# Unrolling the global-attention head loop on four engines and reading the value tiles in place

A Trainium2 kernel in raw Bass, reviewed for correctness before it was run.

## The reference

~~~python
import numpy as np
import jax
import jax.numpy as jnp
def _softmax(x, axis=-1):
    return jax.nn.softmax(x, axis=axis)
def _gelu(x):
    return jax.nn.gelu(x, approximate=True)
def _silu(x):
    return jax.nn.silu(x)
def _sigmoid(x):
    return jax.nn.sigmoid(x)
def _layernorm(x, axis=-1, eps=1e-05):
    m = jnp.mean(x, axis=axis, keepdims=True)
    v = jnp.var(x, axis=axis, keepdims=True)
    return (x - m) / jnp.sqrt(v + eps)
def _scatter_add(tgt, idx, src, axis=0):
    return tgt.at[idx].add(src)
def _segment_sum(src, seg, n):
    return jax.ops.segment_sum(src, seg, n)
kernel_name = 'mk_conv_seq_d2_conv_nchw256_r4_0afe26'
def setup_inputs(seed: int=0):
    np.random.seed(seed)
    _w = jnp.asarray
    def _rec_inputs():
        import jax
        import jax.numpy as jnp
        _gk = jax.random.key(seed)
        x = -0.0003957 + 1 * jax.random.normal(jax.random.fold_in(_gk, 1), (16, 64, 56, 56), jnp.float32)
        return x
    x = _rec_inputs()
    def _L0_conv_setup():
        import jax, jax.numpy as jnp
        import numpy as np
        B, C, RES, WS, HEADS, GROUPS, MLP_DIM = (16, 64, 56, 7, 8, 16, 256)
        HEAD_DIM = C // HEADS
        N = WS * WS
        def _rel_index(ws):
            coords = np.stack(np.meshgrid(np.arange(ws), np.arange(ws), indexing='ij'), 0).reshape(2, -1)
            rel = (coords[:, :, None] - coords[:, None, :]).transpose(1, 2, 0) + ws - 1
            return jnp.asarray(rel[..., 0] * (2 * ws - 1) + rel[..., 1], jnp.int32)
        def _group_norm(x, w, b, groups, eps=1e-05):
            bn, c, h, ww = x.shape
            xg = x.reshape(bn, groups, c // groups, h, ww)
            m = xg.mean((2, 3, 4), keepdims=True)
            v = xg.var((2, 3, 4), keepdims=True)
            xg = (xg - m) * jax.lax.rsqrt(v + eps)
            return xg.reshape(bn, c, h, ww) * w[None, :, None, None] + b[None, :, None, None]
        def _window_cosine_attn(x, qkv_w, qkv_b, logit_scale, bias_table, rel_index, proj_w, proj_b):
            bn, c, hh, ww = x.shape
            nh, nw = (hh // WS, ww // WS)
            xw = x.reshape(bn, c, nh, WS, nw, WS).transpose(0, 2, 4, 3, 5, 1).reshape(bn * nh * nw, N, c)
            qkv = xw @ qkv_w.T + qkv_b
            qkv = qkv.reshape(-1, N, 3, HEADS, HEAD_DIM).transpose(2, 0, 3, 1, 4)
            q, k, v = (qkv[0], qkv[1], qkv[2])
            qn = q / jnp.clip(jnp.linalg.norm(q, axis=-1, keepdims=True), 1e-12)
            kn = k / jnp.clip(jnp.linalg.norm(k, axis=-1, keepdims=True), 1e-12)
            scale = jnp.exp(jnp.minimum(logit_scale, jnp.log(100.0)))[None, :, None, None]
            attn = jnp.einsum('bhnd,bhmd->bhnm', qn, kn) * scale
            bias = bias_table[rel_index].transpose(2, 0, 1)
            attn = jax.nn.softmax(attn + bias[None], axis=-1)
            out = jnp.einsum('bhnm,bhmd->bhnd', attn, v)
            out = out.transpose(0, 2, 1, 3).reshape(-1, N, c) @ proj_w.T + proj_b
            out = out.reshape(bn, nh, nw, WS, WS, c).transpose(0, 5, 1, 3, 2, 4).reshape(bn, c, hh, ww)
            return out
        key = jax.random.key(seed)
        ks = jax.random.split(key, 8)
        s = 0.02
        return {'x': jax.random.normal(ks[0], (B, C, RES, RES), jnp.float32), 'qkv_w': jax.random.normal(ks[1], (3 * C, C), jnp.float32) * s, 'qkv_b': jnp.zeros((3 * C,), jnp.float32), 'logit_scale': jnp.full((HEADS,), np.log(10.0), jnp.float32), 'bias_table': jax.random.normal(ks[2], ((2 * WS - 1) ** 2, HEADS), jnp.float32) * s, 'rel_index': _rel_index(WS), 'proj_w': jax.random.normal(ks[3], (C, C), jnp.float32) * s, 'proj_b': jnp.zeros((C,), jnp.float32), 'gn1_w': jnp.ones((C,), jnp.float32), 'gn1_b': jnp.zeros((C,), jnp.float32), 'gn2_w': jnp.ones((C,), jnp.float32), 'gn2_b': jnp.zeros((C,), jnp.float32), 'mlp_gn_w': jnp.ones((C,), jnp.float32), 'mlp_gn_b': jnp.zeros((C,), jnp.float32), 'mlp_w1': jax.random.normal(ks[4], (MLP_DIM, C), jnp.float32) * s, 'mlp_b1': jnp.zeros((MLP_DIM,), jnp.float32), 'mlp_w2': jax.random.normal(ks[5], (C, MLP_DIM), jnp.float32) * s, 'mlp_b2': jnp.zeros((C,), jnp.float32)}
    _L0_conv_all = _L0_conv_setup()
    _L0_conv_in = {k: v for k, v in _L0_conv_all.items() if k in ('qkv_w', 'qkv_b', 'logit_scale', 'bias_table', 'rel_index', 'proj_w', 'proj_b', 'gn1_w', 'gn1_b', 'gn2_w', 'gn2_b', 'mlp_gn_w', 'mlp_gn_b', 'mlp_w1', 'mlp_b1', 'mlp_w2', 'mlp_b2')}
    del _L0_conv_all
    def _L1_conv_setup():
        import jax, jax.numpy as jnp
        import numpy as np
        HEADS = 4
        key = jax.random.key(seed)
        k1, k2, k3 = jax.random.split(key, 3)
        b, c, h, w = (4, 64, 16, 16)
        x = jax.random.normal(k1, (b, c, h, w), dtype=jnp.float32)
        w_qkv = jax.random.normal(k2, (3 * c, c), dtype=jnp.float32) * c ** (-0.5)
        w_proj = jax.random.normal(k3, (c, c), dtype=jnp.float32) * c ** (-0.5)
        return {'x': x, 'w_qkv': w_qkv, 'w_proj': w_proj}
    _L1_conv_all = _L1_conv_setup()
    _L1_conv_in = {k: v for k, v in _L1_conv_all.items() if k in ('w_qkv', 'w_proj')}
    del _L1_conv_all
    return {'x': x, 'L0_conv_qkv_w': _L0_conv_in['qkv_w'], 'L0_conv_qkv_b': _L0_conv_in['qkv_b'], 'L0_conv_logit_scale': _L0_conv_in['logit_scale'], 'L0_conv_bias_table': _L0_conv_in['bias_table'], 'L0_conv_rel_index': _L0_conv_in['rel_index'], 'L0_conv_proj_w': _L0_conv_in['proj_w'], 'L0_conv_proj_b': _L0_conv_in['proj_b'], 'L0_conv_gn1_w': _L0_conv_in['gn1_w'], 'L0_conv_gn1_b': _L0_conv_in['gn1_b'], 'L0_conv_gn2_w': _L0_conv_in['gn2_w'], 'L0_conv_gn2_b': _L0_conv_in['gn2_b'], 'L0_conv_mlp_gn_w': _L0_conv_in['mlp_gn_w'], 'L0_conv_mlp_gn_b': _L0_conv_in['mlp_gn_b'], 'L0_conv_mlp_w1': _L0_conv_in['mlp_w1'], 'L0_conv_mlp_b1': _L0_conv_in['mlp_b1'], 'L0_conv_mlp_w2': _L0_conv_in['mlp_w2'], 'L0_conv_mlp_b2': _L0_conv_in['mlp_b2'], 'L1_conv_w_qkv': _L1_conv_in['w_qkv'], 'L1_conv_w_proj': _L1_conv_in['w_proj']}
def reference(x, L0_conv_qkv_w, L0_conv_qkv_b, L0_conv_logit_scale, L0_conv_bias_table, L0_conv_rel_index, L0_conv_proj_w, L0_conv_proj_b, L0_conv_gn1_w, L0_conv_gn1_b, L0_conv_gn2_w, L0_conv_gn2_b, L0_conv_mlp_gn_w, L0_conv_mlp_gn_b, L0_conv_mlp_w1, L0_conv_mlp_b1, L0_conv_mlp_w2, L0_conv_mlp_b2, L1_conv_w_qkv, L1_conv_w_proj):
    import jax
    import jax.numpy as jnp
    def _L0_conv_ref(x, qkv_w, qkv_b, logit_scale, bias_table, rel_index, proj_w, proj_b, gn1_w, gn1_b, gn2_w, gn2_b, mlp_gn_w, mlp_gn_b, mlp_w1, mlp_b1, mlp_w2, mlp_b2):
        import jax, jax.numpy as jnp
        import numpy as np
        B, C, RES, WS, HEADS, GROUPS, MLP_DIM = (16, 64, 56, 7, 8, 16, 256)
        HEAD_DIM = C // HEADS
        N = WS * WS
        def _rel_index(ws):
            coords = np.stack(np.meshgrid(np.arange(ws), np.arange(ws), indexing='ij'), 0).reshape(2, -1)
            rel = (coords[:, :, None] - coords[:, None, :]).transpose(1, 2, 0) + ws - 1
            return jnp.asarray(rel[..., 0] * (2 * ws - 1) + rel[..., 1], jnp.int32)
        def _group_norm(x, w, b, groups, eps=1e-05):
            bn, c, h, ww = x.shape
            xg = x.reshape(bn, groups, c // groups, h, ww)
            m = xg.mean((2, 3, 4), keepdims=True)
            v = xg.var((2, 3, 4), keepdims=True)
            xg = (xg - m) * jax.lax.rsqrt(v + eps)
            return xg.reshape(bn, c, h, ww) * w[None, :, None, None] + b[None, :, None, None]
        def _window_cosine_attn(x, qkv_w, qkv_b, logit_scale, bias_table, rel_index, proj_w, proj_b):
            bn, c, hh, ww = x.shape
            nh, nw = (hh // WS, ww // WS)
            xw = x.reshape(bn, c, nh, WS, nw, WS).transpose(0, 2, 4, 3, 5, 1).reshape(bn * nh * nw, N, c)
            qkv = xw @ qkv_w.T + qkv_b
            qkv = qkv.reshape(-1, N, 3, HEADS, HEAD_DIM).transpose(2, 0, 3, 1, 4)
            q, k, v = (qkv[0], qkv[1], qkv[2])
            qn = q / jnp.clip(jnp.linalg.norm(q, axis=-1, keepdims=True), 1e-12)
            kn = k / jnp.clip(jnp.linalg.norm(k, axis=-1, keepdims=True), 1e-12)
            scale = jnp.exp(jnp.minimum(logit_scale, jnp.log(100.0)))[None, :, None, None]
            attn = jnp.einsum('bhnd,bhmd->bhnm', qn, kn) * scale
            bias = bias_table[rel_index].transpose(2, 0, 1)
            attn = jax.nn.softmax(attn + bias[None], axis=-1)
            out = jnp.einsum('bhnm,bhmd->bhnd', attn, v)
            out = out.transpose(0, 2, 1, 3).reshape(-1, N, c) @ proj_w.T + proj_b
            out = out.reshape(bn, nh, nw, WS, WS, c).transpose(0, 5, 1, 3, 2, 4).reshape(bn, c, hh, ww)
            return out
        h = _window_cosine_attn(x, qkv_w, qkv_b, logit_scale, bias_table, rel_index, proj_w, proj_b)
        h = jax.nn.relu(_group_norm(x + h, gn1_w, gn1_b, GROUPS))
        m = _group_norm(h, mlp_gn_w, mlp_gn_b, GROUPS)
        m = jax.nn.relu(jnp.einsum('bchw,ec->behw', m, mlp_w1) + mlp_b1[None, :, None, None])
        m = jnp.einsum('behw,ce->bchw', m, mlp_w2) + mlp_b2[None, :, None, None]
        z = jax.nn.relu(_group_norm(h + m, gn2_w, gn2_b, GROUPS))
        return z
    def _L1_conv_ref(x, w_qkv, w_proj):
        import jax, jax.numpy as jnp
        import numpy as np
        HEADS = 4
        b, c, h, w = x.shape
        heads = HEADS
        d = c // heads
        scale = d ** (-0.5)
        n = h * w
        qkv = jnp.einsum('oc,bchw->bohw', w_qkv, x)
        q, k, v = jnp.split(qkv.reshape(b, 3 * c, n), 3, axis=1)
        q = q.reshape(b, heads, d, n)
        k = k.reshape(b, heads, d, n)
        v = v.reshape(b, heads, d, n)
        attn = jax.nn.softmax(jnp.einsum('bhdn,bhdm->bhnm', q, k) * scale, axis=-1)
        out = jnp.einsum('bhnm,bhdm->bhdn', attn, v).reshape(b, c, h, w)
        return jnp.einsum('oc,bchw->bohw', w_proj, out) + x
    def _gn(v, G=32, eps=1e-05):
        B_, C_, H_, W_ = v.shape
        g = v.reshape(B_, G, C_ // G, H_, W_)
        m = jnp.mean(g, axis=(2, 3, 4), keepdims=True)
        s = jnp.var(g, axis=(2, 3, 4), keepdims=True)
        return ((g - m) / jnp.sqrt(s + eps)).reshape(v.shape)
    def _ln_c(v, eps=1e-06):
        m = jnp.mean(v, axis=1, keepdims=True)
        s = jnp.var(v, axis=1, keepdims=True)
        return (v - m) / jnp.sqrt(s + eps)
    def _ln_t(v, eps=1e-05):
        m = jnp.mean(v, axis=-1, keepdims=True)
        s = jnp.var(v, axis=-1, keepdims=True)
        return (v - m) / jnp.sqrt(s + eps)
    def _to_tokens(v):
        B_, C_, H_, W_ = v.shape
        return v.reshape(B_, C_, H_ * W_).transpose(0, 2, 1)
    def _from_tokens(t, like):
        B_, C_, H_, W_ = like.shape
        return t.transpose(0, 2, 1).reshape(B_, C_, H_, W_)
    x = _L0_conv_ref(x, L0_conv_qkv_w, L0_conv_qkv_b, L0_conv_logit_scale, L0_conv_bias_table, L0_conv_rel_index, L0_conv_proj_w, L0_conv_proj_b, L0_conv_gn1_w, L0_conv_gn1_b, L0_conv_gn2_w, L0_conv_gn2_b, L0_conv_mlp_gn_w, L0_conv_mlp_gn_b, L0_conv_mlp_w1, L0_conv_mlp_b1, L0_conv_mlp_w2, L0_conv_mlp_b2)
    x = _L1_conv_ref(x, L1_conv_w_qkv, L1_conv_w_proj)
    return x
_drawn_inputs = setup_inputs
def setup_inputs(seed=0):
    import zlib
    import numpy as np
    out = dict(_drawn_inputs(seed))
    spreads = {'L0_conv_qkv_b': (0.0, 0.363),
     'L0_conv_logit_scale': (2.3025851249694824, 0.6),
     'L0_conv_proj_b': (0.0, 0.1),
     'L0_conv_gn1_w': (1.0, 0.2),
     'L0_conv_gn1_b': (0.0, 0.1),
     'L0_conv_gn2_w': (1.0, 0.2),
     'L0_conv_gn2_b': (0.0, 0.1),
     'L0_conv_mlp_gn_w': (1.0, 0.6),
     'L0_conv_mlp_gn_b': (0.0, 2.0),
     'L0_conv_mlp_b1': (0.0, 0.38),
     'L0_conv_mlp_b2': (0.0, 0.1)}
    factors = {'L0_conv_qkv_w': 3.373, 'L0_conv_bias_table': 64.0}
    for name, (base, spread) in spreads.items():
        noise = np.random.default_rng([zlib.crc32(name.encode()), seed]).standard_normal(out[name].shape)
        drawn = base * np.exp(spread * noise) if base else spread * noise
        out[name] = jnp.asarray(drawn.astype(out[name].dtype))
    for name, factor in factors.items():
        out[name] = (out[name] * factor).astype(out[name].dtype)
    return out
~~~

## The kernel before

This version passed the check below.

Parts that the change does not touch are left out, as marked.

~~~python
import concourse.bass as bass
from concourse import mybir
from contextlib import ExitStack
IMAGES, CH, RES, WIN = 16, 64, 56, 7
TOKENS = RES * RES
NWIN = (RES // WIN) ** 2
WTOK = WIN * WIN
GROUPS = RES // WIN
GTOK = TOKENS // GROUPS
H0, D0 = 8, 8
H1, D1 = 4, 16
HID = 256
TABLE = (2 * WIN - 1) ** 2
TILES = -(-TOKENS // 128)
PADTOK = TILES * 128
PAIR = 2 * GTOK
PIECES = 6
STACK = PIECES * D1
SHIFT = 3
MAX_HALF = 112
EXP_UNITS = 2 * TILES * 2
MAX_UNITS = TILES * GROUPS
LN100 = 4.605170185988092
def attention_mlp_kernel(nc, x, qkv0, qkv0_b, logit_scale, table, rel_index, proj0, proj0_b, gn1_w, gn1_b,
                         gn2_w, gn2_b, gnm_w, gnm_b, w1, b1, w2, b2, qkv1, proj1,
                         ident, head_sum, group_mean, head_mask, rows, out, scratch_bias, scratch_att, scratch_den,
                         scratch_rden):
    f32, bf16, i32 = mybir.dt.float32, mybir.dt.bfloat16, mybir.dt.int32
    ALU, ACT, AX = mybir.AluOpType, mybir.ActivationFunctionType, mybir.AxisListType
    ctx = ExitStack()
    with ctx:
        def sb(name, shape, dt=f32):
            return ctx.enter_context(nc.sbuf_tensor(name, shape, dt))
        def sem(name):
            return ctx.enter_context(nc.semaphore(name))
# ... lines 36 to 59 left out
        x_in = sb("x_in", [CH, TOKENS])
        x_w = sb("x_w", [CH, PADTOK])
        T2 = sb("T2", [128, TOKENS])
        T3 = sb("T3", [128, TOKENS])
        T4 = sb("T4", [128, PADTOK])
        z_w = sb("z_w", [CH, PADTOK])
        kmask = sb("kmask", [CH, 2, H0, GTOK])
        SP_ = sb("SPx", [128, 4, PAIR])
        PV_ = sb("PVx", [128, 2, 4, 512])
        VB = sb("VB", [2 * WTOK, 2, 8, 4, 32])
        piece_l = sb("piece_l", [128, TOKENS], bf16)
        pieces = [T2[:, :].bitcast(bf16)[:, 0:TOKENS], T2[:, :].bitcast(bf16)[:, TOKENS:2 * TOKENS], piece_l[:, :]]
        QS = sb("QS", [128, H1, PADTOK], bf16)
        KS = sb("KS", [128, H1, PADTOK], bf16)
        small = sb("small", [128, 256])
        nmt = sb("nmt", [3 * TILES, 128], bf16)
        nmp = sb("nmp", [128, 3, TILES], bf16)
        o_st = T2[:, 0:2 * GTOK].rearrange("p (a n) -> p a n", a=2)
        Sb = SP_[:, :, :].rearrange("p a n -> p (a n)").rearrange("p (b c n) -> p b c n", b=2, c=4)
        Sb = SP_[:, :, :].rearrange("p (b c) n -> p b (c n)", b=2)
        hid = SP_[:, :, :]
        E = SP_[:, :, :]
        PT = PV_
        v_all = PV_[:, :, :, :].rearrange("p a b n -> p (a b n)")[:, 0:H1 * TILES * 32]
        v_all = v_all.rearrange("p (h t c) -> p h t c", h=H1, t=TILES)
        v_all_flat = PV_[:, :, :, :].rearrange("p a b n -> p (a b n)")
        QF = QS[:, :, :].rearrange("p h n -> p (h n)")
        KF = KS[:, :, :].rearrange("p h n -> p (h n)")
        x_tw = sb("x_tw", [CH, 2, 8, 2, WTOK])
        v_h = v_all_flat[:, H1 * TILES * 32:(H1 + 1) * TILES * 32].rearrange("p (t c) -> p t c", c=32)
        nmx, den, rden = small[:, 0:32], small[:, 32:64], small[:, 64:96]
        stats = small[0:CH, 96:144].rearrange("p (c s) -> p c s", c=8)
        mv, gd, ge, gt, gp, gA, gB = (small[0:CH, 144 + 4 * i:146 + 4 * i] for i in range(7))
        mxp = small[:, 0:MAX_UNITS]
        nm = small[:, 200:225]
        nr = small[:, 225:250]
        dcomp = small[:, 0:98]
        rdcomp = small[:, 98:196]
        PS = ctx.enter_context(nc.psum_tensor("PS", [128, 8, 512], f32))
        s_w, s_k = sem("weights_loaded"), sem("scale_loaded")
        s_i0, s_i1, s_i2, s_i3, s_i4, s_i5, s_i6 = (sem(f"setup{i}") for i in range(7))
        s_bd, s_bl = sem("bias_stored"), sem("bias_loaded")
        s_setup = sem("setup_chain")
        s_xin, s_xw, s_x2 = sem("x_loaded"), sem("x_by_windows"), sem("x_twice")
        s_qk, s_sq, s_ssq, s_max, s_root, s_qn = (sem(n) for n in (
            "qk_product", "qk_squares", "head_sums", "sums_bounded", "roots", "qk_normalised"))
        s_km = [sem("kmask_even"), sem("kmask_odd")]
        s_S, s_add, s_sub, s_exp0, s_P, s_V, s_vb = (sem(n) for n in (
            "win_scores", "win_biased", "win_shifted", "win_exps", "win_probs", "win_v", "win_v_blocks"))
        s_T, s_PT, s_PV, s_at, s_pr, s_h1 = (sem(n) for n in (
# ... lines 110 to 112 left out
        s_h, s_mi, s_m1, s_hid, s_m2, s_h2, s_z = (sem(n) for n in (
            "h_ready", "mlp_in", "mlp1", "hidden", "mlp2", "residual2", "z_ready"))
        s_gqk, s_ph, s_r, s_pm, s_pl, s_gv, s_va, s_ones = (sem(n) for n in (
            "gqk", "piece_h", "rest", "piece_m", "piece_l", "gv", "v_all_ready", "ones_set"))
        s_st = [sem(f"stacks_loaded{h}") for h in range(H1)]
        s_mx, s_mu, s_nm, s_nt, s_nc, s_sh = (sem(n) for n in (
            "max_scores", "max_taken", "max_pieces", "max_transposed", "max_copied", "shift_loaded"))
        s_vh, s_gs, s_ex, s_gpv, s_o, s_od = (sem(n) for n in (
            "v_head", "scores", "exps", "pv_done", "out_copied", "out_stored"))
        s_al, s_dl, s_dr, s_ds, s_rl, s_ao, s_fp, s_fin, s_out = (sem(n) for n in (
# ... lines 123 to 125 left out
        CD = 64
# ... lines 127 to 131 left out
        NLOAD = 32
        @block.sync
        def _(sp):
# ... lines 135 to 176 left out
            with sp.Fori(0, IMAGES) as b:
                sp.wait_ge(s_xw, b * 8 + 8)
                sp.dma_start(x_in[:], x[bass.ds((b + 1) % IMAGES, 1), :, :].rearrange("o c n -> (o c) n"))\
                  .then_inc(s_xin, 16)
                for g in range(GROUPS):
                    sp.wait_ge(s_qn, b * 4 + g // 2 + 1)
                    if g >= 2:
                        sp.wait_ge(s_S, b * 8 + g - 1)
                    for h in range(H0):
                        sp.dma_start(kmask[D0 * h:D0 * h + D0, g % 2, h, :],
                                     T4[CH + D0 * h:CH + D0 * h + D0, g * GTOK:(g + 1) * GTOK])\
                          .then_inc(s_km[g % 2], 16)
                sp.wait_ge(s_pl, b * 4 + 4)
                sp.wait_ge(s_pm, b * 4 + 4)
                for h in range(H1):
                    for dst, base, order in ((QS, 0, (0, 0, 1, 1, 0, 2)), (KS, CH, (0, 1, 0, 1, 2, 0))):
                        for j, pc in enumerate(order):
                            sp.dma_start(dst[D1 * j:D1 * j + D1, h, 0:TOKENS],
                                         pieces[pc][base + D1 * h:base + D1 * h + D1, :]).then_inc(s_st[h], 16)
                def shift_rows(h):
                    sp.wait_ge(s_nc, b * H1 + h + 1)
                    for pc in range(3):
                        sp.dma_start(QF[STACK + pc:STACK + pc + 1, bass.ds(h * PADTOK, PADTOK)]
                                     .rearrange("p (t n) -> p t n", n=128),
                                     nmt[TILES * pc:TILES * pc + TILES, :]).then_inc(s_sh, 16)
                def store_half(h, half):
                    hd = b * H1 + h
                    sp.wait_ge(s_o, hd * 2 + half + 1)
                    for j in range(4):
                        c0 = (4 * half + j) * GTOK
                        sp.dma_start(scratch_att[bass.ds(h * D1, D1), c0:c0 + GTOK],
                                     o_st[32 * j:32 * j + D1, half, :]).then_inc(s_od, 16)
                        sp.dma_start(scratch_den[bass.ds(h, 1), c0:c0 + GTOK],
                                     o_st[32 * j + D1:32 * j + D1 + 1, half, :]).then_inc(s_od, 16)
                    wait_apart(sp, s_od, hd * 256 + (half + 1) * 128)
                shift_rows(0)
                with sp.Fori(0, H1 - 1) as h:
                    store_half(h, 0)
                    shift_rows(h + 1)
                    store_half(h, 1)
                store_half(H1 - 1, 0)
                store_half(H1 - 1, 1)
                sp.dma_start(dcomp, scratch_den.rearrange("h (a n) -> (h a) n", a=32)).then_inc(s_dl, 16)
                sp.dma_start(T4[0:CH, 0:TOKENS], scratch_att).then_inc(s_al, 16)
                sp.wait_ge(s_dr, b + 1)
                sp.dma_start(scratch_rden.rearrange("h (a n) -> (h a) n", a=32), rdcomp).then_inc(s_ds, 16)
                sp.wait_ge(s_ds, b * 16 + 16)
                for h in range(H1):
                    sp.dma_start(T3[D1 * h:D1 * h + D1, 0:TOKENS], scratch_rden[h, :].partition_broadcast(D1))\
                      .then_inc(s_rl, 16)
                sp.wait_ge(s_fin, b * 8 + 9)
                sp.dma_start(out[bass.ds(b, 1), :, :].rearrange("o c n -> (o c) n"), T2[0:CH, :]).then_inc(s_out, 16)
            sp.wait_ge(s_out, 16 * IMAGES + 16)
        @block.gpsimd
        def _(pl):
            nc.gpsimd.memset(w_p0[:], 0.0).then_inc(s_i0, 1)
            nc.gpsimd.memset(bias[:], 0.0).then_inc(s_i0, 1)
            nc.gpsimd.memset(x_w[:], 0.0).then_inc(s_i1, 1)
            nc.gpsimd.memset(kmask[:], 0.0).then_inc(s_i1, 1)
            nc.gpsimd.memset(VB[:], 0.0).then_inc(s_i1, 1)
            nc.gpsimd.memset(z_w[:, TOKENS:PADTOK], 0.0).then_inc(s_i1, 1)
            nc.gpsimd.memset(T4[:, TOKENS:PADTOK], 0.0).then_inc(s_i1, 1)
            nc.gpsimd.memset(QS[:], 0.0).then_inc(s_i1, 1)
            nc.gpsimd.memset(KS[:], 0.0).then_inc(s_i1, 1)
            pl.wait_ge(s_i1, 7)
            nc.gpsimd.memset(KS[STACK:STACK + SHIFT, :, 0:TOKENS], 1.0).then_inc(s_i1, 1)
            pl.wait_ge(s_i1, 8)
            nc.gpsimd.memset(minus_half, -0.5).then_inc(s_i1, 1)
# ... lines 245 to 250 left out
            reorder(0)
            with pl.Fori(0, IMAGES) as b:
                wait_apart(pl, s_xw, b * 8 + 8)
                for g in range(GROUPS):
# ... lines 255 to 262 left out
                wait_apart(pl, s_PV, b * 8 + 8)
                nc.gpsimd.memset(v_all[:, :, :, D1:32], 1.0).then_inc(s_ones, 1)
                wait_apart(pl, s_ones, b * 2 + 1)
                nc.gpsimd.memset(v_all[TOKENS % 128:128, :, TILES - 1, D1:32], 0.0).then_inc(s_ones, 1)
                pl.wait_ge(s_xin, b * 16 + 32)
                wait_apart(pl, s_h1, b * 8 + 8)
                reorder(b + 1)
        @block.scalar
        def _(act):
            def pair(t, c):
                return t[:, c * PAIR:(c + 1) * PAIR].rearrange("p (a n) -> p a n", a=2)
            HALF = TOKENS // 2
            act.wait_ge(s_i5, 1)
            nc.scalar.activation(qkscale[CH:128, :], scale_raw[CH:128, :], ACT.Exp).then_inc(s_i6, 1)
            act.wait_ge(s_w, 16 * NLOAD)
            with act.Fori(0, IMAGES) as b:
                act.wait_ge(s_out, b * 16 + 16)
                for c in range(4):
                    act.wait_ge(s_qk, b * 4 + c + 1)
                    src = PS[:, 2 * c:2 * c + 2, 0:GTOK]
                    nc.scalar.activation(pair(T2, c), src, ACT.Identity, bias=bqk0).then_inc(s_sq, 1)
                    nc.scalar.activation(pair(T3, c), src, ACT.Square, bias=bqk0).then_inc(s_sq, 1)
                for c in range(4):
                    act.wait_ge(s_max, b * 4 + c + 1)
                    nc.scalar.activation(pair(T3, c), pair(T3, c), ACT.Sqrt).then_inc(s_root, 1)
                for g in range(GROUPS + 1):
                    if g < GROUPS:
                        act.wait_ge(s_sub, b * 8 + g + 1)
                        nc.scalar.activation(Sb[:, g % 2, :], Sb[:, g % 2, :], ACT.Exp).then_inc(s_exp0, 1)
                    if g >= 1:
                        k = g - 1
                        for half in range(2):
                            act.wait_ge(s_T, b * 16 + 2 * k + half + 1)
                            if k >= 2:
                                act.wait_ge(s_PV, b * 8 + k - 1)
                            nc.scalar.activation(PT[0:2 * WTOK, k % 2, 2 * half:2 * half + 2, :],
                                                 PS[0:2 * WTOK, 4:6, :], ACT.Copy).then_inc(s_PT, 1)
                        act.wait_ge(s_PV, b * 8 + k + 1)
                        nc.scalar.activation(T2[:, k * GTOK:(k + 1) * GTOK], PS[:, 7, 0:GTOK], ACT.Copy)\
                          .then_inc(s_at, 1)
                for src, dst, fn, s, i in ((T3, T3, ACT.Relu, s_h, 0), (T3, T2, ACT.Identity, s_mi, 1)):
                    act.wait_ge(s_af, b * 3 + i + 1)
                    for a in range(2):
                        nc.scalar.activation(dst[0:CH, a * HALF:(a + 1) * HALF], src[0:CH, a * HALF:(a + 1) * HALF],
                                             fn, bias=gB[:, 0:1], scale=gA[:, 0:1]).then_inc(s, 1)
                for c in range(GROUPS):
                    act.wait_ge(s_m1, b * 8 + c + 1)
                    if c >= 2:
                        act.wait_ge(s_m2, b * 8 + c - 1)
                    for e in range(2):
                        nc.scalar.activation(hid[:, 2 * (c % 2) + e, 0:GTOK], PS[:, 2 * (c % 2) + e, 0:GTOK],
                                             ACT.Relu, bias=b1c[e]).then_inc(s_hid, 1)
                act.wait_ge(s_af, b * 3 + 3)
                for a in range(2):
                    nc.scalar.activation(z_w[:, a * HALF:(a + 1) * HALF], T3[0:CH, a * HALF:(a + 1) * HALF],
                                         ACT.Relu, bias=gB[:, 0:1], scale=gA[:, 0:1]).then_inc(s_z, 1)
                for c in range(5):
                    if c < 4:
                        act.wait_ge(s_gqk, b * 4 + c + 1)
                        nc.scalar.activation(pair(pieces[0], c), PS[:, 2 * c:2 * c + 2, 0:GTOK], ACT.Copy)\
                          .then_inc(s_ph, 1)
                    if c >= 1:
                        act.wait_ge(s_r, b * 4 + c)
                        nc.scalar.activation(pair(pieces[1], c - 1), pair(T3, c - 1), ACT.Copy).then_inc(s_pm, 1)
                with act.Fori(0, H1) as h:
                    hd = b * H1 + h
                    for u in range(EXP_UNITS):
                        act.wait_ge(s_gs, hd * EXP_UNITS + u + 1)
                        if u >= 4:
                            act.wait_ge(s_gpv, hd * EXP_UNITS + u - 3)
                        nc.scalar.activation(E[:, u % 4, :].rearrange("p (a n) -> p a n", a=2),
                                             PS[:, 2 * (u % 2):2 * (u % 2) + 2, 0:GTOK], ACT.Exp,
                                             scale=D1 ** -0.5).then_inc(s_ex, 1)
        @block.vector
        def _(dve):
            def pair(t, c):
                return t[:, c * PAIR:(c + 1) * PAIR].rearrange("p (a n) -> p a n", a=2)
            dve.wait_ge(s_w, 16 * NLOAD)
            dve.wait_ge(s_k, 16 * H0)
            nc.vector.tensor_scalar(scale_raw[CH:128, :], scale_raw[CH:128, :], LN100, None, ALU.min).then_inc(s_i5, 1)
            nc.vector.memset(qkscale[0:CH, :], 1.0).then_inc(s_setup, 1)
            nc.vector.tensor_copy(idb[:], idf[:]).then_inc(s_setup, 1)
            rel = T3[:, 0:WTOK * WTOK].bitcast(i32)
            hot = [T2[:, 0:WTOK * WTOK], SP_[:, :, :].rearrange("p a n -> p (a n)")[:, 0:WTOK * WTOK]]
            for r in range(2):
                nc.vector.tensor_scalar(hot[r], rel, rows_c[:, r:r + 1], None, ALU.is_equal).then_inc(s_i2, 1)
            NB = WTOK * WTOK // 7
# ... lines 350 to 360 left out
            with dve.Fori(0, IMAGES) as b:
# ... lines 362 to 370 left out
                def normalise_qk(c):
                    dve.wait_ge(s_root, b * 4 + c + 1)
                    sl = slice(c * PAIR, (c + 1) * PAIR)
                    link(nc.vector.reciprocal(T3[:, sl], T3[:, sl]))
                    nc.vector.scalar_tensor_tensor(out=T4[:, sl], in0=T2[:, sl], scalar=qkscale, in1=T3[:, sl],
                                                   op0=ALU.mult, op1=ALU.mult).then_inc(s_qn, 1)
                def shift(g):
                    S = Sb[:, g % 2, :]
# ... lines 379 to 385 left out
                    dve.wait_ge(s_add, b * 8 + g + 1)
                    link(nc.vector.tensor_reduce(nmx, S3, op=ALU.max, axis=AX.X, negate=True))
                    nc.vector.tensor_tensor(S3, S3, nmx.unsqueeze(2).broadcast_to([128, 32, WTOK]), ALU.add)\
                      .then_inc(s_sub, 1)
# ... lines 390 to 421 left out
                def group_norm(i):
                    for c in range(8):
                        last = nc.vector.bn_stats(stats[:, c, :], T3[0:CH, c * GTOK:(c + 1) * GTOK])
                        n[0] += 1
                        last.then_inc(s_cd, 1)
                    wait_apart(dve, s_cd, b * CD + n[0])
                    nc.vector.bn_aggr(mv, stats.rearrange("p c s -> p (c s)")).then_inc(s_gq, 1)
# ... lines 429 to 452 left out
                for c in range(5):
# ... lines 454 to 457 left out
                    if c >= 1:
                        sl = slice((c - 1) * PAIR, c * PAIR)
                        dve.wait_ge(s_pm, b * 4 + c)
                        nc.vector.tensor_tensor(pieces[2][:, sl], T3[:, sl], pieces[1][:, sl], ALU.subtract)\
                          .then_inc(s_pl, 1)
                for k, (t0, t1) in enumerate(((0, 16), (16, TILES))):
                    dve.wait_ge(s_gv, b * 2 + k + 1)
                    nc.vector.tensor_copy(
                        v_all[:, :, t0:t1, 0:D1].rearrange("p h t c -> p t h c"),
                        PS[:, 2 * k:2 * k + 2, :].rearrange("p a n -> p (a n)")[:, 0:(t1 - t0) * CH]
                        .rearrange("p (t h c) -> p t h c", h=H1, c=D1)).then_inc(s_va, 1)
                def take_max(h, n0, n1):
                    for n_ in range(n0, n1):
                        dve.wait_ge(s_mx, (b * H1 + h) * MAX_UNITS + n_ + 1)
                        nc.vector.reduce_max(mxp[:, n_:n_ + 1], PS[:, 5 + n_ % 3, 0:GTOK], axis=AX.X).then_inc(s_mu, 1)
                def shift_pieces(h):
                    m = [0]
                    hd = b * H1 + h
                    def step(ins):
                        m[0] += 1
                        ins.then_inc(s_ch, 1)
                        dve.wait_ge(s_ch, hd * 5 + m[0])
                    dve.wait_ge(s_mu, hd * MAX_UNITS + MAX_UNITS)
                    step(nc.vector.tensor_reduce(nm, mxp.rearrange("p (t q) -> p t q", q=GROUPS), op=ALU.max,
                                                 axis=AX.X, negate=True))
                    step(nc.vector.tensor_copy(nmp[:, 0, :], nm))
                    step(nc.vector.tensor_tensor(nr, nm, nmp[:, 0, :], ALU.subtract))
                    step(nc.vector.tensor_copy(nmp[:, 1, :], nr))
                    step(nc.vector.tensor_tensor(nr, nr, nmp[:, 1, :], ALU.subtract))
                    nc.vector.tensor_copy(nmp[:, 2, :], nr).then_inc(s_nm, 1)
                    dve.wait_ge(s_nt, hd + 1)
                    nc.vector.tensor_copy(nmt[:], PS[0:3 * TILES, 5, 0:64].bitcast(bf16)).then_inc(s_nc, 1)
                def head_values(h):
                    dve.wait_ge(s_va, b * 2 + 2)
                    dve.wait_ge(s_ones, b * 2 + 2)
                    nc.vector.tensor_copy(v_h.rearrange("p t c -> p (t c)"),
                                          v_all_flat[:, bass.ds(h * TILES * 32, TILES * 32)]).then_inc(s_vh, 1)
                def copy_half(h, half):
                    hd = b * H1 + h
                    dve.wait_ge(s_gpv, hd * EXP_UNITS + (half + 1) * EXP_UNITS // 2)
                    for k in range(H1):
                        dve.wait_ge(s_st[k], b * 192 + 192)
                    if half == 1:
                        dve.wait_ge(s_od, hd * 256 + 128)
                    nc.vector.tensor_copy(o_st[:, half, :], PS[:, 4, 0:GTOK]).then_inc(s_o, 1)
                head_values(0)
                take_max(0, 0, MAX_UNITS)
                shift_pieces(0)
                with dve.Fori(0, H1 - 1) as h:
                    take_max(h + 1, 0, MAX_HALF)
                    copy_half(h, 0)
                    take_max(h + 1, MAX_HALF, MAX_UNITS)
                    shift_pieces(h + 1)
                    copy_half(h, 1)
                    head_values(h + 1)
                copy_half(H1 - 1, 0)
                copy_half(H1 - 1, 1)
                dve.wait_ge(s_dl, b * 16 + 16)
                nc.vector.reciprocal(rdcomp, dcomp).then_inc(s_dr, 1)
                dve.wait_ge(s_al, b * 16 + 16)
                dve.wait_ge(s_rl, b * 64 + 64)
                for c in range(4):
                    sl = slice(c * PAIR, (c + 1) * PAIR)
                    nc.vector.tensor_tensor(T4[0:CH, sl], T4[0:CH, sl], T3[0:CH, sl], ALU.mult).then_inc(s_ao, 1)
                for g in range(GROUPS):
                    sl = slice(g * GTOK, (g + 1) * GTOK)
                    dve.wait_ge(s_fp, b * 8 + g + 1)
                    nc.vector.tensor_tensor(T2[0:CH, sl].rearrange("c (i w j) -> c w i j", i=WIN, j=WIN),
                                            PS[0:CH, g, 0:GTOK].rearrange("c (w i j) -> c w i j", i=WIN, j=WIN),
                                            z_w[:, sl].rearrange("c (w i j) -> c w i j", i=WIN, j=WIN),
                                            ALU.add).then_inc(s_fin, 1)
        @block.tensor
        def _(pe):
            mm = nc.tensor.matmul
            pe.wait_ge(s_w, 16 * NLOAD)
            pe.wait_ge(s_i2, 2)
            hot = [T2[:, 0:WTOK * WTOK], SP_[:, :, :].rearrange("p a n -> p (a n)")[:, 0:WTOK * WTOK]]
            NB = WTOK * WTOK // 7
            for c in range(7):
                sl = slice(c * NB, (c + 1) * NB)
                mm(PS[0:H0, c, 0:NB], tab[:, 0, :], hot[0][:, sl], start=True, stop=False)
                mm(PS[0:H0, c, 0:NB], tab[0:TABLE - 128, 1, :], hot[1][0:TABLE - 128, sl], start=False, stop=True)\
                    .then_inc(s_i3, 1)
            mm(PS[0:CH, 7, 0:1], w_p0c[:], bv0, start=True, stop=True).then_inc(s_i3, 1)
            pe.wait_ge(s_setup, 2)
            pe.wait_ge(s_i4, 7)
            pe.wait_ge(s_i1, 9)
            with pe.Fori(0, IMAGES) as b:
                pe.wait_ge(s_fin, b * 8 + 1)
                for c in range(4):
                    pe.wait_ge(s_xw, b * 8 + 2 * c + 2)
                    for i in range(2):
                        g = 2 * c + i
                        last = mm(PS[:, g, 0:GTOK], w_qk0[:], x_w[:, g * GTOK:(g + 1) * GTOK], start=True, stop=True)
                    last.then_inc(s_qk, 1)
                for c in range(4):
                    pe.wait_ge(s_sq, b * 8 + 2 * c + 2)
                    for i in range(2):
                        g = 2 * c + i
                        last = mm(PS[:, g, 0:GTOK], hsum[:], T3[:, g * GTOK:(g + 1) * GTOK], start=True, stop=True)
                    last.then_inc(s_ssq, 1)
                def scores(g):
                    pe.wait_ge(s_km[g % 2], b * 512 + (g // 2 + 1) * 128)
# ... lines 561 to 565 left out
                    for w in range(8):
                        q0 = g * GTOK + w * WTOK
                        last = mm(PS[64 * (w % 2):64 * (w % 2) + 64, w // 2, 0:GTOK], T4[0:CH, q0:q0 + 64],
                                  kmask[:, g % 2, :, w * WTOK:(w + 1) * WTOK], start=True, stop=True)
                    last.then_inc(s_S, 1)
                def values(g):
                    if g >= 1:
                        pe.wait_ge(s_vb, b * 8 + g)
                    pe.wait_ge(s_x2, b * 8 + g + 1)
                    for w in range(8):
                        last = mm(PS[0:2 * WTOK, 6, w * CH:(w + 1) * CH],
                                  x_tw[:, g % 2, w, :, :].rearrange("c a m -> c (a m)"), w_v0[:],
                                  start=True, stop=True)
                    last.then_inc(s_V, 1)
                def transpose(g):
                    pe.wait_ge(s_P, b * 8 + g + 1)
                    for half in range(2):
                        if 2 * g + half >= 1:
                            pe.wait_ge(s_PT, b * 16 + 2 * g + half)
                        for p in range(2):
                            for q in range(4):
                                c0 = (2 * half + p) * GTOK + q * 2 * WTOK
                                last = nc.tensor.transpose(PS[0:2 * WTOK, 4 + p, q * 128:(q + 1) * 128],
                                                           Sb[:, g % 2, c0:c0 + 2 * WTOK], idf[:])
                        last.then_inc(s_T, 1)
                def attend(g):
                    pe.wait_ge(s_PT, b * 16 + 2 * g + 2)
# ... lines 593 to 595 left out
                    for w in range(8):
                        for q in range(4):
                            c0 = q * 128 + 64 * (w % 2)
                            last = mm(PS[32 * q:32 * q + 32, 7, w * WTOK:(w + 1) * WTOK], VB[:, g % 2, w, q, :],
                                      PT[0:2 * WTOK, g % 2, w // 2, c0:c0 + WTOK], start=True, stop=True)
                    last.then_inc(s_PV, 1)
                    pe.wait_ge(s_at, b * 8 + g + 1)
                    mm(PS[0:CH, 7, 0:GTOK], w_p0[:], T2[:, g * GTOK:(g + 1) * GTOK], start=True, stop=True)\
                        .then_inc(s_pr, 1)
                for g in range(GROUPS + 1):
# ... lines 606 to 611 left out
                def group_mean_of(i):
                    wait_apart(pe, s_gq, b * 6 + 2 * i + 1)
                    mm(PS[0:CH, 6, 0:1], gmean[:], mv[:, 0:1], start=True, stop=True).then_inc(s_gr, 1)
                    wait_apart(pe, s_gq, b * 6 + 2 * i + 2)
                    mm(PS[0:CH, 6, 0:1], gmean[:], ge[:, 0:1], start=True, stop=True).then_inc(s_gr, 1)
                group_mean_of(0)
                group_mean_of(1)
                for c in range(9):
                    if c < 8:
# ... lines 621 to 623 left out
                        for e in range(2):
                            last = mm(PS[:, 2 * (c % 2) + e, 0:GTOK], w_1[:, 128 * e:128 * e + 128],
                                      T2[0:CH, c * GTOK:(c + 1) * GTOK], start=True, stop=True)
                        last.then_inc(s_m1, 1)
                    if c >= 1:
                        k = c - 1
# ... lines 630 to 632 left out
                        for e in range(2):
                            last = mm(PS[0:CH, 4 + k % 2, 0:GTOK], w_2[:, e, :], hid[:, 2 * (k % 2) + e, 0:GTOK],
                                      start=(e == 0), stop=(e == 1))
                        last.then_inc(s_m2, 1)
                group_mean_of(2)
                pe.wait_ge(s_z, b * 2 + 2)
                for c in range(4):
                    for i in range(2):
                        g = 2 * c + i
                        last = mm(PS[:, g, 0:GTOK], w_qk1[:], z_w[:, g * GTOK:(g + 1) * GTOK], start=True, stop=True)
                    last.then_inc(s_gqk, 1)
                for t in range(TILES):
                    if t % 16 == 0:
                        pe.wait_ge(s_r, b * 4 + t // 16 + 1)
                    last = mm(PS[:, t // 8, (t % 8) * CH:(t % 8 + 1) * CH], z_w[:, t * 128:(t + 1) * 128], w_v1[:],
                              start=True, stop=True)
                    if t in (15, TILES - 1):
                        last.then_inc(s_gv, 1)
                def max_scores(h, n0, n1):
                    hd = b * H1 + h
                    for n_ in range(n0, n1):
                        if n_ >= 3:
                            pe.wait_ge(s_mu, hd * MAX_UNITS + n_ - 2)
                        mm(PS[:, 5 + n_ % 3, 0:GTOK], QF[0:STACK, bass.ds(h * PADTOK + (n_ // 8) * 128, 128)],
                           KF[0:STACK, bass.ds(h * PADTOK + (n_ % 8) * GTOK, GTOK)],
                           start=True, stop=True).then_inc(s_mx, 1)
                def shift_transposed(h):
                    pe.wait_ge(s_nm, b * H1 + h + 1)
                    nc.tensor.transpose(PS[0:3 * TILES, 5, 0:64].bitcast(bf16),
                                        nmp[:, :, :].rearrange("p c t -> p (c t)"), idb[:]).then_inc(s_nt, 1)
                def attend_head(h, with_next):
                    hd = b * H1 + h
                    pe.wait_ge(s_sh, hd * 48 + 48)
                    pe.wait_ge(s_vh, hd + 1)
                    done = 0
                    for u in range(EXP_UNITS + 1):
                        if u < EXP_UNITS:
                            if u >= 2:
                                pe.wait_ge(s_ex, hd * EXP_UNITS + u - 1)
                            half, kt, i = u // (2 * TILES), (u // 2) % TILES, u % 2
                            for j in range(2):
                                last = mm(PS[:, 2 * (u % 2) + j, 0:GTOK],
                                          KF[0:STACK + SHIFT, bass.ds(h * PADTOK + kt * 128, 128)],
                                          QF[0:STACK + SHIFT, bass.ds(h * PADTOK + (2 * half + i) * PAIR + j * GTOK,
                                                                      GTOK)], start=True, stop=True)
                            last.then_inc(s_gs, 1)
                        if with_next:
                            until = min(MAX_UNITS, (u + 1) * 20 // 9)
                            max_scores(h + 1, done, until)
                            if done < MAX_UNITS and until == MAX_UNITS:
                                shift_at = u + 3
                            done = until
                            if done == MAX_UNITS and u == shift_at:
                                shift_transposed(h + 1)
                        if u >= 1:
                            k = u - 1
                            half, kt, i = k // (2 * TILES), (k // 2) % TILES, k % 2
                            pe.wait_ge(s_ex, hd * EXP_UNITS + k + 1)
                            if k == EXP_UNITS // 2:
                                pe.wait_ge(s_o, hd * 2 + 1)
                            for j in range(2):
                                q0 = 32 * (2 * i + j)
                                last = mm(PS[q0:q0 + 32, 4, 0:GTOK], v_h[:, kt, :],
                                          E[:, k % 4, j * GTOK:(j + 1) * GTOK], start=(kt == 0), stop=(kt == TILES - 1))
                            last.then_inc(s_gpv, 1)
                pe.wait_ge(s_r, b * 4 + 4)
                pe.wait_ge(s_va, b * 2 + 2)
                for k in range(1):
                    pe.wait_ge(s_st[0], b * 192 + 192)
                max_scores(0, 0, MAX_UNITS)
                shift_transposed(0)
                for k in range(1, H1):
                    pe.wait_ge(s_st[k], b * 192 + 192)
                with pe.Fori(0, H1 - 1) as h:
                    attend_head(h, True)
                attend_head(H1 - 1, False)
                for g in range(GROUPS):
                    wait_apart(pe, s_ao, b * 4 + g // 2 + 1)
                    mm(PS[0:CH, g, 0:GTOK], w_p1[:], T4[0:CH, g * GTOK:(g + 1) * GTOK], start=True, stop=True)\
                        .then_inc(s_fp, 1)
def constants():
    import numpy as np
    head = np.arange(128) // D0
    group = np.arange(CH) // 4
    mask = np.repeat(np.arange(2), WTOK)[:, None] == np.repeat(np.arange(2), D0)[None, :]
    return {
        "ident": np.eye(128, dtype=np.float32),
        "head_sum": (head[:, None] == head[None, :]).astype(np.float32),
        "group_mean": (group[:, None] == group[None, :]).astype(np.float32) / 4,
        "head_mask": mask.astype(np.float32),
        "rows": np.stack([np.arange(128), np.arange(128) + 128], 1).astype(np.float32),
    }
_ORDER = ["x", "qkv_w", "qkv_b", "logit_scale", "bias_table", "rel_index", "proj_w", "proj_b", "gn1_w", "gn1_b",
          "gn2_w", "gn2_b", "mlp_gn_w", "mlp_gn_b", "mlp_w1", "mlp_b1", "mlp_w2", "mlp_b2"]
_TRANSPOSED = {"qkv_w", "proj_w", "mlp_w1", "mlp_w2"}
def kernel(**inputs):
    import numpy as np
    import concourse.bacc as bacc
    from concourse.bass_utils import run_bass_kernel_spmd as run
    given = {"x": np.asarray(inputs["x"]).reshape(IMAGES, CH, TOKENS)}
    for name in _ORDER[1:]:
# ... lines 734 to 740 left out
    for name, a in given.items():
        a = np.ascontiguousarray(a)
        arrays["in_" + name] = a
        args.append(nc.dram_tensor("in_" + name, a.shape, mybir.dt.from_np(a.dtype), kind="ExternalInput").ap())
    f32 = mybir.dt.float32
    args.append(nc.dram_tensor("out_0", [IMAGES, CH, TOKENS], f32, kind="ExternalOutput").ap())
    for name, shape in (("scratch_bias", [H0, WTOK * WTOK]), ("scratch_att", [CH, TOKENS]),
                        ("scratch_den", [H1, TOKENS]), ("scratch_rden", [H1, TOKENS])):
        args.append(nc.dram_tensor(name, shape, f32, kind="Internal").ap())
    nc.disable_value_cache = True
    attention_mlp_kernel(nc, *args)
    r = run(nc, [arrays], core_ids=[0])
    return r.results[0]["out_0"].reshape(IMAGES, CH, RES, RES)
~~~

## The change

The global attention ran heads 0 to 2 (all four on the scalar engine) through a runtime `Fori`, with register offsets into flattened views of `QS` and `KS` and a per-head copy of the values into `v_h`. The new version unrolls the heads in Python on the sync, scalar, vector and tensor engines, so every slice is static. The probability-times-value matmuls then read `v_all[:, h, kt, :]` directly. The `head_values` copies and their `s_vh` handshake go away, and the tensor engine waits on `s_ones` instead.

~~~diff
--- before.py
+++ after.py
@@ -81,13 +81,9 @@
         E = SP_[:, :, :]
         PT = PV_
         v_all = PV_[:, :, :, :].rearrange("p a b n -> p (a b n)")[:, 0:H1 * TILES * 32]
         v_all = v_all.rearrange("p (h t c) -> p h t c", h=H1, t=TILES)
-        v_all_flat = PV_[:, :, :, :].rearrange("p a b n -> p (a b n)")
-        QF = QS[:, :, :].rearrange("p h n -> p (h n)")
-        KF = KS[:, :, :].rearrange("p h n -> p (h n)")
         x_tw = sb("x_tw", [CH, 2, 8, 2, WTOK])
-        v_h = v_all_flat[:, H1 * TILES * 32:(H1 + 1) * TILES * 32].rearrange("p (t c) -> p t c", c=32)
         nmx, den, rden = small[:, 0:32], small[:, 32:64], small[:, 64:96]
         stats = small[0:CH, 96:144].rearrange("p (c s) -> p c s", c=8)
         mv, gd, ge, gt, gp, gA, gB = (small[0:CH, 144 + 4 * i:146 + 4 * i] for i in range(7))
         mxp = small[:, 0:MAX_UNITS]
@@ -195,23 +191,23 @@
                                          pieces[pc][base + D1 * h:base + D1 * h + D1, :]).then_inc(s_st[h], 16)
                 def shift_rows(h):
                     sp.wait_ge(s_nc, b * H1 + h + 1)
                     for pc in range(3):
-                        sp.dma_start(QF[STACK + pc:STACK + pc + 1, bass.ds(h * PADTOK, PADTOK)]
+                        sp.dma_start(QS[STACK + pc:STACK + pc + 1, h, :]
                                      .rearrange("p (t n) -> p t n", n=128),
                                      nmt[TILES * pc:TILES * pc + TILES, :]).then_inc(s_sh, 16)
                 def store_half(h, half):
                     hd = b * H1 + h
                     sp.wait_ge(s_o, hd * 2 + half + 1)
                     for j in range(4):
                         c0 = (4 * half + j) * GTOK
-                        sp.dma_start(scratch_att[bass.ds(h * D1, D1), c0:c0 + GTOK],
+                        sp.dma_start(scratch_att[h * D1:(h + 1) * D1, c0:c0 + GTOK],
                                      o_st[32 * j:32 * j + D1, half, :]).then_inc(s_od, 16)
-                        sp.dma_start(scratch_den[bass.ds(h, 1), c0:c0 + GTOK],
+                        sp.dma_start(scratch_den[h:h + 1, c0:c0 + GTOK],
                                      o_st[32 * j + D1:32 * j + D1 + 1, half, :]).then_inc(s_od, 16)
                     wait_apart(sp, s_od, hd * 256 + (half + 1) * 128)
                 shift_rows(0)
-                with sp.Fori(0, H1 - 1) as h:
+                for h in range(H1 - 1):
                     store_half(h, 0)
                     shift_rows(h + 1)
                     store_half(h, 1)
                 store_half(H1 - 1, 0)
@@ -323,9 +319,9 @@
                           .then_inc(s_ph, 1)
                     if c >= 1:
                         act.wait_ge(s_r, b * 4 + c)
                         nc.scalar.activation(pair(pieces[1], c - 1), pair(T3, c - 1), ACT.Copy).then_inc(s_pm, 1)
-                with act.Fori(0, H1) as h:
+                for h in range(H1):
                     hd = b * H1 + h
                     for u in range(EXP_UNITS):
                         act.wait_ge(s_gs, hd * EXP_UNITS + u + 1)
                         if u >= 4:
@@ -486,31 +482,24 @@
                     step(nc.vector.tensor_tensor(nr, nr, nmp[:, 1, :], ALU.subtract))
                     nc.vector.tensor_copy(nmp[:, 2, :], nr).then_inc(s_nm, 1)
                     dve.wait_ge(s_nt, hd + 1)
                     nc.vector.tensor_copy(nmt[:], PS[0:3 * TILES, 5, 0:64].bitcast(bf16)).then_inc(s_nc, 1)
-                def head_values(h):
-                    dve.wait_ge(s_va, b * 2 + 2)
-                    dve.wait_ge(s_ones, b * 2 + 2)
-                    nc.vector.tensor_copy(v_h.rearrange("p t c -> p (t c)"),
-                                          v_all_flat[:, bass.ds(h * TILES * 32, TILES * 32)]).then_inc(s_vh, 1)
                 def copy_half(h, half):
                     hd = b * H1 + h
                     dve.wait_ge(s_gpv, hd * EXP_UNITS + (half + 1) * EXP_UNITS // 2)
                     for k in range(H1):
                         dve.wait_ge(s_st[k], b * 192 + 192)
                     if half == 1:
                         dve.wait_ge(s_od, hd * 256 + 128)
                     nc.vector.tensor_copy(o_st[:, half, :], PS[:, 4, 0:GTOK]).then_inc(s_o, 1)
-                head_values(0)
                 take_max(0, 0, MAX_UNITS)
                 shift_pieces(0)
-                with dve.Fori(0, H1 - 1) as h:
+                for h in range(H1 - 1):
                     take_max(h + 1, 0, MAX_HALF)
                     copy_half(h, 0)
                     take_max(h + 1, MAX_HALF, MAX_UNITS)
                     shift_pieces(h + 1)
                     copy_half(h, 1)
-                    head_values(h + 1)
                 copy_half(H1 - 1, 0)
                 copy_half(H1 - 1, 1)
                 dve.wait_ge(s_dl, b * 16 + 16)
                 nc.vector.reciprocal(rdcomp, dcomp).then_inc(s_dr, 1)
@@ -652,30 +641,30 @@
                     hd = b * H1 + h
                     for n_ in range(n0, n1):
                         if n_ >= 3:
                             pe.wait_ge(s_mu, hd * MAX_UNITS + n_ - 2)
-                        mm(PS[:, 5 + n_ % 3, 0:GTOK], QF[0:STACK, bass.ds(h * PADTOK + (n_ // 8) * 128, 128)],
-                           KF[0:STACK, bass.ds(h * PADTOK + (n_ % 8) * GTOK, GTOK)],
+                        mm(PS[:, 5 + n_ % 3, 0:GTOK], QS[0:STACK, h, (n_ // 8) * 128:(n_ // 8 + 1) * 128],
+                           KS[0:STACK, h, (n_ % 8) * GTOK:(n_ % 8 + 1) * GTOK],
                            start=True, stop=True).then_inc(s_mx, 1)
                 def shift_transposed(h):
                     pe.wait_ge(s_nm, b * H1 + h + 1)
                     nc.tensor.transpose(PS[0:3 * TILES, 5, 0:64].bitcast(bf16),
                                         nmp[:, :, :].rearrange("p c t -> p (c t)"), idb[:]).then_inc(s_nt, 1)
                 def attend_head(h, with_next):
                     hd = b * H1 + h
                     pe.wait_ge(s_sh, hd * 48 + 48)
-                    pe.wait_ge(s_vh, hd + 1)
+                    pe.wait_ge(s_ones, b * 2 + 2)
                     done = 0
                     for u in range(EXP_UNITS + 1):
                         if u < EXP_UNITS:
                             if u >= 2:
                                 pe.wait_ge(s_ex, hd * EXP_UNITS + u - 1)
                             half, kt, i = u // (2 * TILES), (u // 2) % TILES, u % 2
                             for j in range(2):
+                                c = 4 * half + 2 * i + j
                                 last = mm(PS[:, 2 * (u % 2) + j, 0:GTOK],
-                                          KF[0:STACK + SHIFT, bass.ds(h * PADTOK + kt * 128, 128)],
-                                          QF[0:STACK + SHIFT, bass.ds(h * PADTOK + (2 * half + i) * PAIR + j * GTOK,
-                                                                      GTOK)], start=True, stop=True)
+                                          KS[0:STACK + SHIFT, h, kt * 128:(kt + 1) * 128],
+                                          QS[0:STACK + SHIFT, h, c * GTOK:(c + 1) * GTOK], start=True, stop=True)
                             last.then_inc(s_gs, 1)
                         if with_next:
                             until = min(MAX_UNITS, (u + 1) * 20 // 9)
                             max_scores(h + 1, done, until)
@@ -691,9 +680,9 @@
                             if k == EXP_UNITS // 2:
                                 pe.wait_ge(s_o, hd * 2 + 1)
                             for j in range(2):
                                 q0 = 32 * (2 * i + j)
-                                last = mm(PS[q0:q0 + 32, 4, 0:GTOK], v_h[:, kt, :],
+                                last = mm(PS[q0:q0 + 32, 4, 0:GTOK], v_all[:, h, kt, :],
                                           E[:, k % 4, j * GTOK:(j + 1) * GTOK], start=(kt == 0), stop=(kt == TILES - 1))
                             last.then_inc(s_gpv, 1)
                 pe.wait_ge(s_r, b * 4 + 4)
                 pe.wait_ge(s_va, b * 2 + 2)
@@ -702,9 +691,9 @@
                 max_scores(0, 0, MAX_UNITS)
                 shift_transposed(0)
                 for k in range(1, H1):
                     pe.wait_ge(s_st[k], b * 192 + 192)
-                with pe.Fori(0, H1 - 1) as h:
+                for h in range(H1 - 1):
                     attend_head(h, True)
                 attend_head(H1 - 1, False)
                 for g in range(GROUPS):
                     wait_apart(pe, s_ao, b * 4 + g // 2 + 1)
~~~

## The check

The check is the build for the chip, then a run in the instruction-level simulator with its race detector on. The run must end, and the outputs must be finite and agree with the reference within bounds. The ways it can end:

A. it passes
B. a data race: two accesses to the same memory (SBUF, PSUM or DRAM) that nothing orders, a PSUM bank conflict among them
C. a semaphore race: a wait that different increments can meet, or an increment or clear that is not ordered with a wait and can change what the wait sees
D. deadlock or hang: instructions wait on each other for ever, whether the build finds the cycle, the simulator stops, or the run times out
E. NaN or inf turns up in an output or on the way
F. wrong values: finite, but they differ from the reference by more than the check allows
G. a read of memory that was never written or still holds another tile's data, or an access out of bounds
H. the build refuses the kernel: no space, an operand or instruction that the hardware rules do not allow, or a check of the builder such as low-precision accumulation
I. the chip stops the program with an error

## The review, before the run

**Indices.** The old query offset `(2 * half + i) * PAIR + j * GTOK` equals `(4*half + 2*i + j) * GTOK`, which is the new `c * GTOK`. Key tiles `kt*128`, max tiles `(n_//8)*128` and chunks `(n_%8)*GTOK` match the flattened forms. `QS[STACK + pc:STACK + pc + 1, h, :]` is 3200 columns and splits into 25 × 128. The scratch slices match too. `hd = b * H1 + h` has the same value with a Python `h`. Safe.

**`v_all`.**
- The vector engine writes columns 0:16 and signals `s_va`; the tensor engine waits for `b * 2 + 2` before any head.
- GpSimd writes columns 16:32 with two chained memsets, so `s_ones` ends image b at 2b+2, the value now waited for in `attend_head`.
- The next overwrite is `PT` in image b+1, after the scalar engine waits on `s_out`.
- The operand is still [128, 32] fp32 with unit step, as `v_h` was. Padding rows are zero. Safe.

**Scores and `E`.** Banks 0–3 are guarded by `s_ex`, and `E` slots by `s_gpv` at `u - 3`. At a head boundary `s_gs` for u=0 follows the previous head's last PV matmul in tensor-engine order. Unchanged.

**Banks 5–7 and `nmt`.** `s_sh` at `hd*48+48` implies `s_nc`, hence every `take_max` of that head and the copy out of bank 5. Three DMAs of 16 give 48. Safe.

**`o_st`.** Eight DMAs of 16 give 128 per half. `copy_half(h, 1)` waits for `hd * 256 + 128`, and the sync engine drains each half in turn. Safe.

**PSUM bank 4.** All PV matmuls accumulate into `PS[q0:q0 + 32, 4, 0:GTOK]`, and `copy_half` reads `PS[:, 4, 0:GTOK]`.
- Between the halves of one head, the order is `if k == EXP_UNITS // 2: pe.wait_ge(s_o, hd * 2 + 1)`. There is no `s_o` wait at k = 0.
- Across heads, the old order came from `pe.wait_ge(s_vh, hd + 1)`. `head_values(h + 1)` followed `copy_half(h, 1)` on the vector engine, so `s_vh` also said that bank 4 had been drained. That wait is now gone.

What is left, head by head:
- **Head 0:** the tensor engine has waited for `s_r` at `b * 4 + 4`, and for `s_fin` since the previous image. Ordered.
- **Heads 1 and 2:** at u=1, `until` is 40//9 = 4, so `max_scores` reaches n_=3 and waits for `s_mu >= hd*200 + 1`. That `take_max` follows `copy_half(h - 1, 1)` on the vector engine, and the wait precedes the PV matmul of k=0. Ordered by luck.
- **Head 3:** `attend_head(H1 - 1, False)` issues no `max_scores`. Before its first bank-4 write the tensor engine waits only for `s_sh`, `s_ones` and `s_ex`.
  - `s_sh` comes from `shift_rows(3)`, which depends on `shift_pieces(3)`. That is before `copy_half(2, 1)` on the vector engine, and before `store_half(2, 1)` on the sync engine.
  - `s_ones` comes from GpSimd, much earlier.
  - `s_ex` comes from the scalar engine, which waits only on tensor-engine semaphores here.
  - No chain leads from `copy_half(2, 1)` to this matmul.

So in every image the k=0 and k=1 matmuls of head 3, both with `start=True`, overwrite the four quadrants of bank 4 with nothing ordering them after the vector engine's read of head 2's second half.

By time the copy would probably win: about 0.5 µs against two score matmuls plus an exp of 784 columns, over 1 µs. Values may therefore come out right, but a detector that follows semaphores should report the pair. The Trainium skill's PSUM page says a tensor-engine write and a vector-engine read of one bank and quadrant must be guarded by a semaphore.

**Deadlock.** Only waits on completed work were added. The interleaving of 112 and 200 max units against `s_gpv` is unchanged. `s_vh` has no visible waiter left.

**Build.** The unroll roughly doubles the tensor engine's head code, from two copies to four, with fewer registers. No limit is evident.

The place that deserves the least trust is the first PV matmul of head 3 on bank 4.

A 12%, B 80%, C 2%, D 2%, E 0.5%, F 1.5%, G 0.5%, H 1%, I 0.5%.

Forecast: B

## The result

The version failed with a data race.

~~~text
PsumBankConflict: PSUM bank conflict (core 0): PE WRITE(PS) and the earlier DVE READ(PS) both use PSUM bank 4, partitions 0-31, and nothing orders them: the earlier instruction is DVE instruction #989 and engine PE is only synchronized with DVE instructions through #988. Two engines may not access one 2048-byte PSUM bank within the same 32-partition quadrant at the same time, reads included and whether or not their bytes overlap (here partitions 0-127 on DVE and 0-31 on PE): the bank is one single-ported RAM per partition and the hardware does not arbitrate. On trn2 the NEFF runs to completion and NRT reports TRAINIUM_NC_ERROR_TYPE_PSUM_COLLISION (NRT_EXEC_COMPLETED_WITH_ERR, code 1004), a colliding read can return corrupted data and a colliding Activation or DVE write is mostly dropped; measured for every pairing of a PE write, an Activation read or write and a DVE read or write in one block, clean across quadrants and across banks. Order the two with a semaphore wait, or put them on different banks. (neuron-cc's scheduler fences such pairs, in a pass concourse does not run; Tile serializes the accesses to each PSUM bank.)
Prior Instruction I-17164 : DVE TensorCopy wait:S[out_stored]>=R[DVE_tmp_17161] out=[dt.float32@T2_set+392:[[3136, 128], [1, 392]]] in=[dt.float32@PS_set+2048:[[4096, 128], [1, 392]]]  update:S[out_copied]++1
Current Instruction I-32441 :  PE Matmult wait:S[exps]>=R[PE_tmp_32438] out=[dt.float32@PS_set+2048:[[4096, 32], [1, 392]]] in=[dt.float32@SPx_set:[[3136, 128], [1, 392]], dt.float32@PVx_set+2400:[[4096, 128], [1, 32]]] start_tensor_calc=True stop_tensor_calc=False tile_size=(128, 32) tile_position=(0, 0) 
~~~

## The repair

A later version passed the same check. Against the failing version:

~~~diff
--- before.py
+++ after.py
@@ -673,18 +673,20 @@
                             done = until
                             if done == MAX_UNITS and u == shift_at:
                                 shift_transposed(h + 1)
                         if u >= 1:
                             k = u - 1
                             half, kt, i = k // (2 * TILES), (k // 2) % TILES, k % 2
                             pe.wait_ge(s_ex, hd * EXP_UNITS + k + 1)
                             if k == EXP_UNITS // 2:
                                 pe.wait_ge(s_o, hd * 2 + 1)
+                            elif k == 0 and h > 0:
+                                pe.wait_ge(s_o, hd * 2)
                             for j in range(2):
                                 q0 = 32 * (2 * i + j)
                                 last = mm(PS[q0:q0 + 32, 4, 0:GTOK], v_all[:, h, kt, :],
                                           E[:, k % 4, j * GTOK:(j + 1) * GTOK], start=(kt == 0), stop=(kt == TILES - 1))
                             last.then_inc(s_gpv, 1)
                 pe.wait_ge(s_r, b * 4 + 4)
                 pe.wait_ge(s_va, b * 2 + 2)
                 for k in range(1):
                     pe.wait_ge(s_st[0], b * 192 + 192)
~~~

## Why

**The fault.** PSUM bank 4 holds the probability-times-value sums of every head. The tensor engine accumulates into `PS[q0:q0 + 32, 4, 0:GTOK]`, and the vector engine empties the bank in `copy_half` with `nc.vector.tensor_copy(o_st[:, half, :], PS[:, 4, 0:GTOK])`. Within one head the second half waits at `if k == EXP_UNITS // 2: pe.wait_ge(s_o, hd * 2 + 1)`. Nothing comparable stands at k = 0.

Before the change, `pe.wait_ge(s_vh, hd + 1)` opened each head. On the vector engine `head_values(h + 1)` followed `copy_half(h, 1)`, so `s_vh` also said that bank 4 had been emptied. The change removed the value copy, since `v_all[:, h, kt, :]` is now read in place, and that ordering went with it. Its substitute, `pe.wait_ge(s_ones, b * 2 + 2)`, follows GpSimd's memsets and says nothing about the vector engine's later reads.

**Which matmul.** The message decodes from its operands.
- The value operand is `PVx_set+2400`. `v_all` has 25 × 32 = 800 elements per head, so 2400 is h = 3, kt = 0.
- The other operand, `SPx_set` at offset 0, is `E` slot 0, j = 0.
- kt = 0 in the second half would be k = 50 or 51, that is slot 2 or 3. So this is k = 0, i = 0, partitions 0-31.
- The read writes `T2_set+392`, which is `o_st[:, 1, :]`, and waits on `out_stored`. It is a second-half copy.

In code order the last second-half copy before this matmul is `copy_half(2, 1)`.

**Why only head 3.** For h = 1 and 2, `max_scores` at u = 1 reaches n_ = 3. It waits there for the first `take_max` of head h + 1, which comes after `copy_half(h - 1, 1)` on the vector engine. That wait precedes the k = 0 matmul. `attend_head(H1 - 1, False)` has no `max_scores`. Its strongest link to the vector engine is `s_sh`, which rests on `s_nc`, the last step of `shift_pieces(3)`. The next vector instruction in code order is `copy_half(2, 1)`. This fits "only synchronized with DVE instructions through #988" with the read at #989. Head 0 follows the earlier phases of its own image, which the tensor engine waits for (`s_r`, `s_va`).

**The repair.** The two lines `elif k == 0 and h > 0:` and `pe.wait_ge(s_o, hd * 2)` remove the fault. `s_o` rises twice per head, so `hd * 2` is its value once `copy_half(h - 1, 1)` has completed. The tensor engine then writes only after the read. The k = 1 matmuls follow in tensor-engine order and need no wait of their own.

This is a cure, because the wait is on the reader's own completion. For h = 3 it supplies the missing edge. For h = 1 and 2 it states directly what `s_mu` gave by accident. It adds no cycle: `copy_half(h - 1, 1)` waits for tensor-engine work already issued during the previous head, for stores of the first half, and for the stack loads (`s_st`), which the tensor engine has already waited for.

The repair keeps the unrolled loops, the static slices of `QS` and `KS`, the scratch slices, the in-place value read and the `s_ones` wait. It passed, so none of these had to be undone.

**Not settled.** The output does not name the image, and no values from the failing version are shown. Whether the conflict would disappear with the wait added for h = 3 alone was not run.

## On a chip

Yes, it could do harm: the Trainium skill's page "PSUM — Partial Sum Buffer" says a TensorE write and a VectorE read that meet in one bank and quadrant raise `PSUM_COLLISION`, and the read mostly returns wrong data. The harm needs a real overlap in time, or a late copy that would then store head 3's sums as head 2's. By the rough timing in the review the copy would usually finish first, so harm on any given run is possible rather than certain; no chip run is shown.

## The review in hindsight

The forecast and the place were right. The deciding step was to ask what else the removed `s_vh` wait had guaranteed: "so `s_vh` also said that bank 4 had been drained. That wait is now gone." The review then looked for a replacement chain head by head, instead of accepting that data dependences on `v_all` were still covered.

Separating heads 1 and 2, covered through `s_mu` at n_ = 3, from head 3, called with `with_next` False, led to the exact matmul. The tool's operand offsets confirm head 3, k = 0 and the second-half copy. The statement that `s_sh` reaches only to `shift_pieces(3)`, just before `copy_half(2, 1)`, agrees with the message's #988 and #989.

One small imprecision: in "waits for `s_mu >= hd*200 + 1`" the `hd` is that of the next head inside `max_scores`, not the head being attended. The conclusion is unaffected.

## What to carry to other kernels

When a change deletes a copy together with its semaphore, list everything that came earlier in the signalling engine's program order, because the wait may also have protected an unrelated buffer or PSUM bank. For each PSUM bank that is reused, find the wait that orders the first new matmul after the last read, and prefer one on the reader's own semaphore. Check the last trip of a loop separately: work that is skipped there, such as prefetch for a next head, may have supplied the ordering by accident.
